# A change to a kernel

A Trainium2 kernel in raw Bass. Each change is traced through the code before it is run; then its result is given, and at the end why.

## The inputs

From the reference program:

~~~python
kernel_name = 'mk_xattn_seq_d2_seqx_r4_2eff22'
~~~

The reference program's inputs, by name, type and shape:

~~~text
x: float32 [64, 256, 256]
ctx_1024: float32 [64, 77, 256]
L0_xattn_trans_W: float32 [512, 256]
L0_xattn_trans_b: float32 [256]
L1_xattn_Wq: float32 [3, 256, 256]
L1_xattn_bq: float32 [3, 256]
L1_xattn_Wk: float32 [3, 256, 256]
L1_xattn_bk: float32 [3, 256]
L1_xattn_Wv: float32 [3, 256, 256]
L1_xattn_bv: float32 [3, 256]
L1_xattn_gamma: float32 [3, 256]
L1_xattn_beta: float32 [3, 256]
L1_xattn_Wff: float32 [3, 256, 256]
L1_xattn_bff: float32 [3, 256]
~~~

## The kernel

This version passes the check below. Parts that the changes do not touch are left out, as marked.

~~~python
from contextlib import ExitStack
import numpy as np
import concourse.bass as bass
from concourse import mybir
ALU = mybir.AluOpType
ACT = mybir.ActivationFunctionType
AX = mybir.AxisListType
F32 = mybir.dt.float32
F32R = mybir.dt.float32r
BF16 = mybir.dt.bfloat16
P = 128
LAYERS = 3
HEADS = 4
EPS = 1e-8
LEAK = 0.2
COL_BQ, COL_BK, COL_GAMMA, COL_BETA, COL_BFF, COL_BT = 0, 1, 2, 3, 4, 5
HEAD_OF_SLOT = [0, 2, 1, 3]
ISSUE_ORDER = [0, 2, 1, 3]
def build_program(nc, x_t, ctx_t, ctx_n, w_align, w_qkvf, columns, bv_row, identity, out_t):
    batches, D, S = x_t.shape
    T_CTX = ctx_n.shape[1]
    DT = D // P
    ST = S // P
    DH = D // HEADS
    ROUNDS = batches // 2
    CTX_PAD = T_CTX + T_CTX % 2
    VH = DH + 1
    assert D == 2 * P and S == 2 * P and DH == 64 and batches % 2 == 0 and T_CTX < P
    CHAINS = range(2)
    with ExitStack() as ctx:
        def sb(name, shape, dt=F32):
            return ctx.enter_context(nc.sbuf_tensor(name, shape, dt))
        def sb2(name, shape, dt=F32):
            return [sb(f"{name}_{c}", shape, dt) for c in "ab"]
        def sem(name):
            return ctx.enter_context(nc.semaphore(name))
        def sem2(name):
            return [sem(f"{name}_{c}") for c in "ab"]
        stage_w = sb("stage_w", [P, 2, 4, D])
        wa_hi = sb("wa_hi", [P, 2 * DT, D], F32R)
        wa_lo = sb("wa_lo", [P, 2 * DT, D], F32R)
# ... lines 42 to 58 left out
        ct_hi = sb2("ct_hi", [P, DT, CTX_PAD], F32R)
        ct_lo = sb2("ct_lo", [P, DT, CTX_PAD], F32R)
        cn = sb2("cn", [P, D])
        c_sum = sb2("c_sum", [P, 1])
# ... lines 63 to 67 left out
        align_pt = sb2("align_pt", [P, S])
        cw = sb2("cw", [P, D])
        th = sb2("th", [P, DT, S])
# ... lines 71 to 77 left out
        keep_k = sb2("keep_k", [P, ST])
        keep_bf = sb2("keep_bf", [P, ST], BF16)
# ... lines 80 to 105 left out
        ps = [ctx.enter_context(nc.psum_tensor(f"ps_{c}", [P, 4, 512], F32)) for c in "ab"]
# ... lines 107 to 109 left out
        w_split = sem("w_split")
        const_rd = sem("const_rd")
        bias_rd = sem("bias_rd")
        pad_rd = sem("pad_rd")
        batch_in = sem2("batch_in")
        out_sent = sem2("out_sent")
        al_sc_mm, al_cw_mm, al_pt_mm, al_x_mm = (sem2(s) for s in ("al_sc_mm", "al_cw_mm", "al_pt_mm", "al_x_mm"))
        nat_mm, q_mm, k_mm, row_mm = (sem2(s) for s in ("nat_mm", "q_mm", "k_mm", "row_mm"))
        va_mm, vb_mm = (sem2(s) for s in ("va_mm", "vb_mm"))
        sc_mm, pt_mm, av_mm, zt_mm, ff_mm = (sem2(s) for s in ("sc_mm", "pt_mm", "av_mm", "zt_mm", "ff_mm"))
        al_e_rd, cw_rd, th_rd = (sem2(s) for s in ("al_e_rd", "cw_rd", "th_rd"))
        nat_rd, q_rd, kraw_rd, p_rd = (sem2(s) for s in ("nat_rd", "q_rd", "kraw_rd", "p_rd"))
        pta_rd, lnt_rd, u_rd = (sem2(s) for s in ("pta_rd", "lnt_rd", "u_rd"))
        x_split, ct_split, csum_rd = (sem2(s) for s in ("x_split", "ct_split", "csum_rd"))
        al_max_rd, al_rs_rd, al_p_rd, al_pt_rd = (sem2(s) for s in ("al_max_rd", "al_rs_rd", "al_p_rd", "al_pt_rd"))
        keepq_rd, keepk_rd, row_rd, none_rd = (sem2(s) for s in ("keepq_rd", "keepk_rd", "row_rd", "none_rd"))
        keepv_rd, vcol_rd, max_rd, ptd_rd = (sem2(s) for s in ("keepv_rd", "vcol_rd", "max_rd", "ptd_rd"))
        rsum_rd, rscale_rd, att_rd, res_rd, bn_rd = (sem2(s) for s in ("rsum_rd", "rscale_rd", "att_rd", "res_rd", "bn_rd"))
        va_rd, vb_rd = (sem2(s) for s in ("va_rd", "vb_rd"))
        mv_rd, var_rd, stde_rd, rstd_rd, z_rd = (sem2(s) for s in ("mv_rd", "var_rd", "stde_rd", "rstd_rd", "z_rd"))
        lnhi_rd, ffl_rd, enc_rd, enchi_rd, final_rd = (sem2(s) for s in ("lnhi_rd", "ffl_rd", "enc_rd", "enchi_rd", "final_rd"))
        lnlo_rd, enclo_rd = (sem2(s) for s in ("lnlo_rd", "enclo_rd"))
        k_rd = [sem2(f"k{m}_rd") for m in range(DT)]
        std_rd = sem2("std_rd")
        def nth(it, l, j=1, per=1):
            return it * (LAYERS * per) + (l * per + j)
        def nth_vb(it, l):
            return it * (LAYERS - 1) + l
        def key_blocks(l):
            return [(0, T_CTX)] if l == 0 else [(s * P, P) for s in range(ST)]
        def bank2(c, b):
            return ps[c][:, b].rearrange("p (m s) -> p m s", m=2)
        BANK_Q, BANK_NATURAL, BANK_ROW = 0, 2, 3
        BANK_K = [[1, 1]] + [[1, 2]] * (LAYERS - 1)
        BANK_VA, BANK_VB, BANK_ZT, BANK_FF = 3, 0, 0, 3
        BANK_OF_TURN = [1, 2, 0, 3]
        BANK_MIX = 1
        BANK_AL_SCORES, BANK_AL_CW = 1, 2
        BANK_AL_X = [2, 0]
        def run_steps(fori, do):
            A, B = 0, 1
            def tail(c, l, it):
                return dict(first=["spread"], keys=["center"], scores_a=["norm", "norm_parts"], values_b=["feed"], turn_a=["leak_a"],
                            turn_b=["leak_b", "encode"]), c, l, it
            def align(c, it):
                return dict(natural=["align_scores"], values_b=["align_turn"],
                            turn_a=["align_out"], turn_b=["align_encode"]), c, 0, it
            def split(c, it):
                return dict(turn_b=["align_split"]), c, 0, it
            def attention(c, l, it, *between):
                head = ["natural", "queries", "keys", "values_a"] if l else ["keys", "natural", "queries", "values_a"]
                def others(name):
                    for places, c2, l2, it2 in between:
                        for other in places.get(name, []):
                            do(other, c2, it2, l2)
                for name in head + ["scores_a", "scores_b", "values_b", "turn_a", "turn_b", "mix"]:
                    do(name, c, it, l)
                    if name == head[0]:
                        others("first")
                    others(name)
            def alone(*groups):
                for places, c, l, it in groups:
                    for names in places.values():
                        for name in names:
                            do(name, c, it, l)
            def chain_round(it_b, it_a, first, last):
                attention(A, 0, it_a, *([] if first else [tail(B, 0, it_b)]))
                if first:
                    alone(tail(A, 0, it_a))
                else:
                    attention(B, 1, it_b, tail(A, 0, it_a))
                attention(A, 1, it_a, *([split(B, it_a)] if first else [tail(B, 1, it_b), split(B, it_a)]))
                if first:
                    alone(tail(A, 1, it_a))
                else:
                    attention(B, 2, it_b, tail(A, 1, it_a))
                coming = [] if last else [split(A, it_a + 1)]
                attention(A, 2, it_a, *([] if first else [tail(B, 2, it_b)]), align(B, it_a), *coming)
                attention(B, 0, it_a, *([tail(A, 2, it_a)] if last else [tail(A, 2, it_a), align(A, it_a + 1)]))
            alone(split(A, 0), align(A, 0))
            chain_round(None, 0, True, False)
            with fori(0, ROUNDS - 2) as it:
                chain_round(it, it + 1, False, False)
            chain_round(ROUNDS - 2, ROUNDS - 1, False, True)
            alone(tail(B, 0, ROUNDS - 1))
            for l in (1, 2):
                attention(B, l, ROUNDS - 1)
                alone(tail(B, l, ROUNDS - 1))
        block = ctx.enter_context(nc.Block())
        W_LOADS = 1 + LAYERS
        @block.sync
        def _(sp):
            def load(c, b):
                sp.dma_start(xt[c][:], x_t[b].rearrange("(k p) s -> p k s", p=P)).then_inc(batch_in[c], 16)
                sp.dma_start(ct[c][:, :, 0:T_CTX], ctx_t[b].rearrange("(k p) s -> p k s", p=P)).then_inc(batch_in[c], 16)
                sp.dma_start(cn[c][0:T_CTX, :], ctx_n[b]).then_inc(batch_in[c], 16)
            sp.dma_start(cols[:], columns).then_inc(const_in, 16)
            sp.dma_start(ident[:], identity).then_inc(const_in, 16)
            sp.dma_start(bv[0:1], bv_row).then_inc(const_in, 16)
            sp.dma_start(bv[32:33], bv_row).then_inc(const_in, 16)
            sp.dma_start(stage_w[:, 0], w_align.rearrange("(k p) n -> p k n", p=P)).then_inc(w_in[0], 16)
            for c in CHAINS:
                load(c, c)
            n = 1
            for l in range(LAYERS):
                for pair in range(2):
                    if n >= 2:
                        sp.wait_ge(w_split, 2 * (n - 1))
                    sp.dma_start(stage_w[:, n % 2].rearrange("p (w k) n -> p w k n", w=2),
                                 w_qkvf[l, 2 * pair:2 * pair + 2].rearrange("w (k p) n -> p w k n", p=P)).then_inc(w_in[n % 2], 16)
                    n += 1
            sp.dma_start(wk0[:], w_qkvf[0, 1].rearrange("(k p) n -> p k n", p=P)).then_inc(wk0_in, 16)
            def next_batch(c, it):
                sp.wait_ge(enc_rd[c], nth(it, 0, DT, DT))
                sp.wait_ge(k_mm[c], nth(it, 0, DT, DT))
                sp.wait_ge(va_mm[c], nth(it, 0))
                load(c, (it + 1) * 2 + c)
            def store(c, it):
                sp.wait_ge(final_rd[c], DT * it + DT)
                sp.dma_start(out_t[it * 2 + c].rearrange("(k p) s -> p k s", p=P), final[c][:]).then_inc(out_sent[c], 16)
            A, B = CHAINS
            next_batch(A, 0)
            store(A, 0)
            next_batch(B, 0)
            with sp.Fori(0, ROUNDS - 2) as it:
                next_batch(A, it + 1)
                store(B, it)
                store(A, it + 1)
                next_batch(B, it + 1)
            store(B, ROUNDS - 2)
            store(A, ROUNDS - 1)
            store(B, ROUNDS - 1)
            for c in CHAINS:
                sp.wait_ge(out_sent[c], 16 * ROUNDS)
        @block.tensor
        def _(pe):
            def three(out, a_hi, a_lo, b_hi, b_lo, first, last):
                pe.matmul(out, a_hi, b_hi, start=first, stop=False)
                pe.matmul(out, a_hi, b_lo, start=False, stop=False)
                return pe.matmul(out, a_lo, b_hi, start=False, stop=last)
            def project(out, l, w, m, hi, lo):
                for k in range(DT):
                    mm = three(out[:, m, :], w_hi[:, l, w, k, m * P:(m + 1) * P], w_lo[:, l, w, k, m * P:(m + 1) * P],
                               hi[:, k, :], lo[:, k, :], k == 0, k == DT - 1)
                return mm
            def align_scores(c, it, l):
                pe.wait_ge(batch_in[c], it * 48 + 48)
                pe.wait_ge(att_rd[c], nth(it, 0, 0, ST))
                for s in range(ST):
                    for k in range(DT):
                        mm = pe.matmul(ps[c][:, BANK_AL_SCORES, s * P:s * P + T_CTX], xt[c][:, k, s * P:(s + 1) * P],
                                       ct[c][:, k, 0:T_CTX], start=k == 0, stop=k == DT - 1)
                mm.then_inc(al_sc_mm[c], 1)
                pe.wait_ge(ct_split[c], 2 * it + 2)
                for k in range(DT):
                    mm = three(ps[c][0:T_CTX, BANK_AL_CW, 0:D], ct_hi[c][:, k, 0:T_CTX], ct_lo[c][:, k, 0:T_CTX],
                               wa_hi[:, DT + k, :], wa_lo[:, DT + k, :], k == 0, k == DT - 1)
                mm.then_inc(al_cw_mm[c], 1)
            def align_turn(c, it, l):
                pe.wait_ge(al_p_rd[c], it + 1)
                for s in range(ST):
                    mm = pe.transpose(ps[c][0:T_CTX, BANK_AL_SCORES, s * P:(s + 1) * P], align_p[c][:, s, :], ident[:])
                mm.then_inc(al_pt_mm[c], 1)
            def align_out(c, it, l):
                pe.wait_ge(x_split[c], 2 * it + 2)
                pe.wait_ge(cw_rd[c], it + 1)
                for m in range(DT):
                    if m == 1:
                        pe.wait_ge(lnt_rd[c], nth(it, 0, 0, DT))
                    for k in range(DT):
                        three(ps[c][:, BANK_AL_X[m], 0:S], wa_hi[:, k, m * P:(m + 1) * P], wa_lo[:, k, m * P:(m + 1) * P],
                              xt_hi[c][:, k, :], xt_lo[c][:, k, :], k == 0, False)
                pe.wait_ge(al_pt_rd[c], it + 1)
                for m in range(DT):
                    pe.matmul(ps[c][:, BANK_AL_X[m], 0:S], cw[c][0:T_CTX, m * P:(m + 1) * P], align_pt[c][0:T_CTX, :],
                              start=False, stop=True).then_inc(al_x_mm[c], 1)
            def natural(c, it, l):
                pe.wait_ge(enc_rd[c], nth(it, l, DT, DT))
                if l == 0:
                    pe.wait_ge(th_rd[c], DT * it + DT)
                else:
                    pe.wait_ge(att_rd[c], nth(it, l, 0, ST))
                for s in range(ST):
                    for m in range(DT):
                        mm = pe.transpose(bank2(c, BANK_NATURAL)[:, s, m * P:(m + 1) * P], enc_t[c][:, m, s * P:(s + 1) * P], ident[:])
                mm.then_inc(nat_mm[c], 1)
            def queries(c, it, l):
                pe.wait_ge(enchi_rd[c], nth(it, l, DT, DT))
                pe.wait_ge(enclo_rd[c], nth(it, l, DT, DT))
                if l > 0:
                    pe.wait_ge(lnt_rd[c], nth(it, l, 0, DT))
                for m in range(DT):
                    mm = project(bank2(c, BANK_Q), l, 0, m, enc_hi[c], enc_lo[c])
                mm.then_inc(q_mm[c], 1)
            def keys(c, it, l):
                def row():
                    pe.wait_ge(u_rd[c], nth(it, l, 0))
                    pe.wait_ge(keepk_rd[c], 2 * nth(it, l))
                    for b, (t, n) in enumerate(key_blocks(l)):
                        mm = pe.matmul(ps[c][:, BANK_ROW, t:t + n], keep_bf[c][0:n, b:b + 1].broadcast_to([n, P]), ident_bf[0:n, 0:n],
                                       start=True, stop=True)
                    mm.then_inc(row_mm[c], 1)
                if l == 0:
                    pe.wait_ge(al_pt_rd[c], it + 1)
                    for m in range(DT):
                        for k in range(DT):
                            mm = pe.matmul(bank2(c, BANK_K[l][m])[:, m, 0:T_CTX], wk0[:, k, m * P:(m + 1) * P], ct[c][:, k, 0:T_CTX],
                                           start=k == 0, stop=k == DT - 1)
                        mm.then_inc(k_mm[c], 1)
                    row()
                else:
                    project(bank2(c, BANK_K[l][0]), l, 1, 0, enc_hi[c], enc_lo[c]).then_inc(k_mm[c], 1)
                    row()
                    pe.wait_ge(nat_rd[c], nth(it, l))
                    project(bank2(c, BANK_K[l][1]), l, 1, 1, enc_hi[c], enc_lo[c]).then_inc(k_mm[c], 1)
            def value_block(c, l, b, bank, half_of_bank):
                t, n = key_blocks(l)[b]
# ... lines 327 to 331 left out
                return pe.matmul(out, ones_r[:, 0:n], bv_split[:, l, :], start=False, stop=True)
            def values_a(c, it, l):
                pe.wait_ge(row_rd[c], nth(it, l))
                value_block(c, l, 0, BANK_VA, 0).then_inc(va_mm[c], 1)
            def values_b(c, it, l):
                if l > 0:
                    pe.wait_ge(p_rd[c], nth(it, l, 2, 2 * HEADS))
                    value_block(c, l, 1, BANK_VB, 0).then_inc(vb_mm[c], 1)
            def scores(c, it, l, s):
                n = T_CTX if l == 0 else S
                for j in ISSUE_ORDER:
                    h = HEAD_OF_SLOT[j]
                    if s == 0 and h % 2 == 0:
                        pe.wait_ge(q_rd[c], nth(it, l, h // 2 + 1, DT))
                        pe.wait_ge(k_rd[h // 2][c], nth(it, l))
                    rows = slice(DH * (h % 2), DH * (h % 2) + DH)
                    mm = pe.matmul(bank2(c, 2 * s + j // 2)[:, j % 2, 0:n], qt[c][rows, h // 2, s * P:(s + 1) * P],
                                   kt[c][rows, h // 2, 0:n], start=True, stop=True)
                    if j % 2 == 1:
                        mm.then_inc(sc_mm[c], 1)
            def scores_a(c, it, l):
                pe.wait_ge(q_rd[c], nth(it, l, DT, DT))
                pe.wait_ge(kraw_rd[c], nth(it, l, 1, DT))
                scores(c, it, l, 0)
            def scores_b(c, it, l):
                pe.wait_ge(nat_rd[c], nth(it, l))
                pe.wait_ge(kraw_rd[c], nth(it, l, DT, DT))
                pe.wait_ge(va_rd[c], nth(it, l))
                scores(c, it, l, 1)
            def turn(c, it, l, slots):
                for j in slots:
# ... lines 363 to 365 left out
                    for b, (t, n) in enumerate(key_blocks(l)):
                        for s in range(ST):
                            mm = pe.transpose(bank2(c, BANK_OF_TURN[j])[0:n, b, s * P:(s + 1) * P], prob[c][:, s, j, t:t + n], ident[:])
                    mm.then_inc(pt_mm[c], 1)
            def turn_a(c, it, l):
                turn(c, it, l, (0, 1))
            def turn_b(c, it, l):
                turn(c, it, l, (2, 3))
            def mix(c, it, l):
                pe.wait_ge(vcol_rd[c], nth(it, l))
                pe.wait_ge(va_rd[c], nth(it, l))
# ... lines 377 to 379 left out
                for s in range(ST):
                    for j in range(HEADS):
# ... lines 382 to 384 left out
                        for b, (t, n) in enumerate(blocks):
                            mm = pe.matmul(ps[c][:, BANK_MIX + s, h * VH:(h + 1) * VH], prob_t[c][0:n, j, b, s * P:(s + 1) * P],
                                           v[c][0:n, b, h, :], start=b == 0, stop=b == len(blocks) - 1)
                    mm.then_inc(av_mm[c], 1)
            def norm(c, it, l):
                for s in range(ST):
                    pe.wait_ge(z_rd[c], nth(it, l, s + 1, ST))
                    for m in range(DT):
                        mm = pe.transpose(bank2(c, BANK_ZT)[:, m, s * P:(s + 1) * P], z[c][:, s, m * P:(m + 1) * P], ident[:])
                mm.then_inc(zt_mm[c], 1)
            def feed(c, it, l):
                pe.wait_ge(lnhi_rd[c], nth(it, l, DT, DT))
                pe.wait_ge(lnlo_rd[c], nth(it, l, DT, DT))
                for m in range(DT):
                    mm = project(bank2(c, BANK_FF), l, 3, m, ln_hi[c], ln_lo[c])
                mm.then_inc(ff_mm[c], 1)
            steps = dict(align_scores=align_scores, align_turn=align_turn, align_out=align_out,
                         natural=natural, queries=queries, keys=keys, values_a=values_a, values_b=values_b, scores_a=scores_a,
                         scores_b=scores_b, turn_a=turn_a, turn_b=turn_b, mix=mix,
                         norm=norm, feed=feed)
            pe.wait_ge(const_in, 64)
            pe.wait_ge(const_rd, 4)
            pe.wait_ge(bias_rd, 3)
            pe.wait_ge(w_split, 2 * (1 + 2 * LAYERS))
            pe.wait_ge(wk0_in, 16)
            run_steps(pe.Fori, lambda name, c, it, l: steps[name](c, it, l) if name in steps else None)
        @block.scalar
        def _(act):
            def col(kind, l, m):
                return cols[:, kind, l, m:m + 1]
            def align_scores(c, it, l):
                act.wait_ge(al_max_rd[c], it + 1)
                for s in range(ST):
                    act.activation(align_e[c][:, s, :], ps[c][:, BANK_AL_SCORES, s * P:s * P + T_CTX], ACT.Exp,
                                   bias=align_nmax[c][:, s:s + 1], accum_out=align_sum[c][:, s:s + 1]).then_inc(al_e_rd[c], 1)
                act.wait_ge(al_cw_mm[c], it + 1)
                act.activation(cw[c][0:T_CTX, :], ps[c][0:T_CTX, BANK_AL_CW, 0:D], ACT.Copy).then_inc(cw_rd[c], 1)
            def enc_high(c, it, l):
                for m in range(DT):
                    act.wait_ge(enc_rd[c], nth(it, l, m + 1, DT))
                    act.activation(enc_hi[c][:, m, :], enc_t[c][:, m, :], ACT.Copy).then_inc(enchi_rd[c], 1)
            def align_out(c, it, l):
                for m in range(DT):
                    act.wait_ge(al_x_mm[c], DT * it + m + 1)
                    act.activation(th[c][:, m, :], ps[c][:, BANK_AL_X[m], 0:S], ACT.Tanh, bias=col(COL_BT, 0, m)).then_inc(th_rd[c], 1)
            def align_encode(c, it, l):
                enc_high(c, it, 0)
            def natural(c, it, l):
                act.wait_ge(nat_mm[c], nth(it, l))
                for s in range(ST):
                    ins = act.activation(enc_n[c][:, s, :], bank2(c, BANK_NATURAL)[:, s, :], ACT.Copy, accum_out=enc_sum[c][:, s:s + 1])
                ins.then_inc(nat_rd[c], 1)
            def queries(c, it, l):
                for m in range(DT):
                    act.wait_ge(q_mm[c], nth(it, l))
                    act.activation(qt[c][:, m, :], bank2(c, BANK_Q)[:, m, :], ACT.Relu, bias=bq_scaled[:, l, m:m + 1],
                                   scale=float(DH) ** -0.5).then_inc(q_rd[c], 1)
            def keys(c, it, l):
                n = T_CTX if l == 0 else S
                act.wait_ge(row_mm[c], nth(it, l))
                for m in range(DT):
                    act.wait_ge(k_rd[m][c], nth(it, l, 0))
                act.activation(keep_row[c][:, 0:n], ps[c][:, BANK_ROW, 0:n], ACT.Copy, accum_out=any_keep[c][:]).then_inc(row_rd[c], 1)
                for m in range(DT):
                    act.wait_ge(k_mm[c], nth(it, l, m + 1 if l else DT, DT))
                    act.activation(kt_raw[c][:, m, 0:n], bank2(c, BANK_K[l][m])[:, m, 0:n], ACT.Relu, bias=col(COL_BK, l, m)
                                   ).then_inc(kraw_rd[c], 1)
            def values_a(c, it, l):
                n = key_blocks(l)[0][1]
                act.wait_ge(keepv_rd[c], nth(it, l))
                act.wait_ge(va_mm[c], nth(it, l))
                act.activation(v[c][0:n, 0, :, 0:DH], bank2(c, BANK_VA)[0:n, 0, :].rearrange("p (h d) -> p h d", h=HEADS), ACT.Relu,
                               scale=keep_v[c][0:n, 0:1]).then_inc(va_rd[c], 1)
# ... lines 458 to 464 left out
            def scores_a(c, it, l):
                exps(c, it, l, 0, (0,))
            def scores_b(c, it, l):
                exps(c, it, l, 0, (1, 2, 3))
            def values_b(c, it, l):
                exps(c, it, l, 1, range(HEADS))
            def turn(c, it, l, j):
                n, nb = (T_CTX, 1) if l == 0 else (P, ST)
                act.wait_ge(pt_mm[c], nth(it, l, j + 1, HEADS))
                act.activation(prob_t[c][0:n, j, 0:nb, :], bank2(c, BANK_OF_TURN[j])[0:n, 0:nb, :], ACT.Copy).then_inc(pta_rd[c], 1)
            def turn_a(c, it, l):
                turn(c, it, l, 0)
            def turn_b(c, it, l):
                turn(c, it, l, 2)
            def norm(c, it, l):
                act.wait_ge(zt_mm[c], nth(it, l))
                for m in range(DT):
                    act.activation(ln_t[c][:, m, :], bank2(c, BANK_ZT)[:, m, :], ACT.Identity, bias=col(COL_BETA, l, m),
                                   scale=col(COL_GAMMA, l, m)).then_inc(lnt_rd[c], 1)
            def encode(c, it, l):
                if l < LAYERS - 1:
                    enc_high(c, it, l + 1)
            def align_split(c, it, l):
                act.wait_ge(batch_in[c], it * 48 + 48)
                act.wait_ge(al_x_mm[c], DT * it)
                act.activation(xt_hi[c][:], xt[c][:], ACT.Copy).then_inc(x_split[c], 1)
            def feed(c, it, l):
                act.wait_ge(ff_mm[c], nth(it, l))
                for m in range(DT):
                    ins = act.activation(ff[c][:, m, :], bank2(c, BANK_FF)[:, m, :], ACT.Identity, bias=col(COL_BFF, l, m))
                ins.then_inc(u_rd[c], 1)
            steps = dict(align_split=align_split, align_scores=align_scores, align_out=align_out, align_encode=align_encode, natural=natural, keys=keys, queries=queries,
                         values_a=values_a, scores_a=scores_a, scores_b=scores_b, values_b=values_b, turn_a=turn_a, turn_b=turn_b, norm=norm, feed=feed, encode=encode)
            act.wait_ge(const_in, 64)
            act.wait_ge(const_rd, 4)
            run_steps(act.Fori, lambda name, c, it, l: steps[name](c, it, l) if name in steps else None)
        @block.gpsimd
        def _(pool):
            def spread(c, it, l):
                pool.wait_ge(var_rd[c], nth(it, l, 2, ST))
                pool.tensor_tensor(std[c][:], var[c][:], half[:], ALU.pow).then_inc(std_rd[c], 1)
            def align_split(c, it, l):
                pool.wait_ge(x_split[c], 2 * it + 1)
                pool.tensor_tensor(xt_lo[c][:], xt[c][:], xt_hi[c][:].bitcast(F32), ALU.subtract).then_inc(x_split[c], 1)
            def keys(c, it, l):
                n = T_CTX if l == 0 else S
                pool.wait_ge(kraw_rd[c], nth(it, l, 2, DT))
                pool.wait_ge(row_rd[c], nth(it, l))
                pool.tensor_tensor(kt[c][:, 1, 0:n], kt_raw[c][:, 1, 0:n], keep_row[c][:, 0:n], ALU.mult).then_inc(k_rd[1][c], 1)
            def enc_low(c, it, l):
                for m in range(DT):
                    pool.wait_ge(enchi_rd[c], nth(it, l, m + 1, DT))
                    pool.tensor_tensor(enc_lo[c][:, m, :], enc_t[c][:, m, :], enc_hi[c][:, m, :].bitcast(F32), ALU.subtract
                                       ).then_inc(enclo_rd[c], 1)
            def encode(c, it, l):
                last = l == LAYERS - 1
                if last:
                    pool.wait_ge(out_sent[c], 16 * it)
                for m in range(DT):
                    pool.wait_ge(ffl_rd[c], nth(it, l, m + 1, DT))
                    pool.tensor_tensor((final if last else enc_t)[c][:, m, :], ff[c][:, m, :], ln_t[c][:, m, :], ALU.add
                                       ).then_inc((final_rd if last else enc_rd)[c], 1)
                if not last:
                    enc_low(c, it, l + 1)
            def align_out(c, it, l):
                for m in range(DT):
                    pool.wait_ge(th_rd[c], DT * it + m + 1)
                    pool.tensor_tensor(enc_t[c][:, m, :], th[c][:, m, :], xt[c][:, m, :], ALU.add).then_inc(enc_rd[c], 1)
            def align_encode(c, it, l):
                enc_low(c, it, 0)
            pool.wait_ge(const_rd, 4)
            steps = dict(keys=keys, spread=spread, encode=encode, align_split=align_split, align_out=align_out, align_encode=align_encode)
            run_steps(pool.Fori, lambda name, c, it, l: steps[name](c, it, l) if name in steps else None)
        @block.vector
        def _(dve):
# ... lines 540 to 546 left out
            dve.tensor_copy(ident_bf[:], ident[:]).then_inc(const_rd, 1)
            dve.tensor_scalar(bq_scaled[:], cols[:, COL_BQ], float(DH) ** -0.5, None, ALU.mult).then_inc(const_rd, 1)
            dve.wait_ge(bias_rd, 1)
            dve.tensor_copy(ones_r[:], ones_f[:]).then_inc(const_rd, 1)
# ... lines 551 to 560 left out
                dve.tensor_copy(hi, stage_w[:, n % 2]).then_inc(w_split, 1)
                dve.wait_ge(w_split, 2 * n + 1)
                dve.tensor_tensor(lo, stage_w[:, n % 2], hi.bitcast(F32), ALU.subtract).then_inc(w_split, 1)
            def align_split(c, it, l):
                dve.wait_ge(batch_in[c], it * 48 + 48)
                dve.wait_ge(pad_rd, 6)
                if not (isinstance(it, int) and it == 0):
                    dve.wait_ge(va_mm[c], nth(it, 0) - LAYERS)
                dve.tensor_copy(ct_hi[c][:, :, 0:T_CTX], ct[c][:, :, 0:T_CTX]).then_inc(ct_split[c], 1)
                dve.tensor_reduce(c_sum[c][0:T_CTX], cn[c][0:T_CTX, :], AX.X, ALU.add).then_inc(csum_rd[c], 1)
                dve.wait_ge(ct_split[c], 2 * it + 1)
                dve.tensor_tensor(ct_lo[c][:, :, 0:T_CTX], ct[c][:, :, 0:T_CTX], ct_hi[c][:, :, 0:T_CTX].bitcast(F32),
                                  ALU.subtract).then_inc(ct_split[c], 1)
            def align_scores(c, it, l):
                dve.wait_ge(csum_rd[c], it + 1)
                for out in (keep_bf, keep_k):
                    dve.tensor_scalar(out[c][0:T_CTX, 0:1], c_sum[c][0:T_CTX], 0.0, None, ALU.not_equal).then_inc(keepk_rd[c], 1)
                dve.wait_ge(al_sc_mm[c], it + 1)
                dve.tensor_reduce(align_nmax[c][:], ps[c][:, BANK_AL_SCORES, 0:S].rearrange("p (s t) -> p s t", s=ST)[:, :, 0:T_CTX], AX.X,
                                  ALU.max, negate=True).then_inc(al_max_rd[c], 1)
                dve.wait_ge(al_e_rd[c], 2 * it + 2)
                dve.reciprocal(align_rsum[c][:], align_sum[c][:]).then_inc(al_rs_rd[c], 1)
                dve.wait_ge(al_rs_rd[c], it + 1)
                dve.tensor_tensor(align_p[c][:], align_e[c][:], align_rsum[c][:].unsqueeze(2).broadcast_to([P, ST, T_CTX]),
                                  ALU.mult).then_inc(al_p_rd[c], 1)
            def align_turn(c, it, l):
                dve.wait_ge(al_pt_mm[c], it + 1)
                dve.tensor_copy(align_pt[c][0:T_CTX, :], ps[c][0:T_CTX, BANK_AL_SCORES, 0:S]).then_inc(al_pt_rd[c], 1)
            def natural(c, it, l):
                dve.wait_ge(nat_rd[c], nth(it, l))
                if l > 0:
                    for out in (keep_bf, keep_k):
                        dve.tensor_scalar(out[c][:], enc_sum[c][:], 0.0, None, ALU.not_equal).then_inc(keepk_rd[c], 1)
                dve.tensor_scalar(keep_q[c][:], enc_sum[c][:], 0.0, None, ALU.not_equal).then_inc(keepq_rd[c], 1)
            def keys(c, it, l):
                n, nb, keys = (T_CTX, 1, T_CTX) if l == 0 else (P, ST, S)
                dve.wait_ge(keepk_rd[c], 2 * nth(it, l))
                dve.wait_ge(row_rd[c], nth(it, l))
                dve.tensor_scalar(none_keep[c][:], any_keep[c][:], 0.0, None, ALU.is_equal).then_inc(none_rd[c], 1)
                dve.wait_ge(kraw_rd[c], nth(it, l, 1, DT))
                dve.tensor_tensor(kt[c][:, 0, 0:keys], kt_raw[c][:, 0, 0:keys], keep_row[c][:, 0:keys], ALU.mult).then_inc(k_rd[0][c], 1)
                dve.wait_ge(none_rd[c], nth(it, l))
                dve.tensor_scalar(keep_v[c][0:n, 0:nb], keep_k[c][0:n, 0:nb], none_keep[c][0:n, 0:1], None,
# ... lines 604 to 607 left out
            def maxes(c, it, l, bank):
                n = T_CTX if l == 0 else S
                dve.wait_ge(sc_mm[c], nth(it, l, bank + 1, 2 * ST))
                dve.tensor_reduce(nmax[c][:, bank // 2, 2 * (bank % 2):2 * (bank % 2) + 2], bank2(c, bank)[:, :, 0:n],
                                  AX.X, ALU.max, negate=True).then_inc(max_rd[c], 1)
            def scores_a(c, it, l):
                maxes(c, it, l, 0)
                maxes(c, it, l, 1)
            def scores_b(c, it, l):
                maxes(c, it, l, 2)
            def values_b(c, it, l):
                maxes(c, it, l, 3)
                if l > 0:
                    dve.wait_ge(vb_mm[c], nth_vb(it, l))
                    dve.tensor_scalar(v[c][:, 1, :, 0:DH], bank2(c, BANK_VB)[:, 0, :].rearrange("p (h d) -> p h d", h=HEADS),
                                      keep_v[c][:, 1:2], 0.0, ALU.mult, ALU.max).then_inc(vb_rd[c], 1)
            def turn(c, it, l, j):
                n, nb = (T_CTX, 1) if l == 0 else (P, ST)
                dve.wait_ge(pt_mm[c], nth(it, l, j + 1, HEADS))
                dve.tensor_copy(prob_t[c][0:n, j, 0:nb, :], bank2(c, BANK_OF_TURN[j])[0:n, 0:nb, :]).then_inc(ptd_rd[c], 1)
            def turn_a(c, it, l):
                turn(c, it, l, 1)
            def turn_b(c, it, l):
                turn(c, it, l, 3)
            def stats(c, it, l, s):
                dve.wait_ge(res_rd[c], nth(it, l, s + 1, ST))
                dve.bn_stats(bn[c][:, s, :], res[c][:, s, :]).then_inc(bn_rd[c], 1)
            def variance(c, it, l, s):
                dve.wait_ge(mv_rd[c], nth(it, l, s + 1, ST))
                dve.tensor_scalar(var[c][:, s:s + 1], mv[c][:, s, 1:2], D / (D - 1.0), None, ALU.mult).then_inc(var_rd[c], 1)
            def mix(c, it, l):
                att_h = att[c][:].rearrange("p s (h d) -> p s h d", h=HEADS)
                def mixed(s):
                    return ps[c][:, BANK_MIX + s, 0:HEADS * VH].rearrange("p (h d) -> p h d", h=HEADS)
                def denominators(s):
                    dve.wait_ge(av_mm[c], nth(it, l, s + 1, ST))
                    dve.reciprocal(rsum[c][:, s], mixed(s)[:, :, DH]).then_inc(rsum_rd[c], 1)
                def factors(s):
                    dve.wait_ge(rsum_rd[c], nth(it, l, s + 1, ST))
                    dve.tensor_scalar(rscale[c][:, s], rsum[c][:, s], keep_q[c][:, s:s + 1], None, ALU.mult).then_inc(rscale_rd[c], 1)
                def attended(s):
                    dve.wait_ge(rscale_rd[c], nth(it, l, s + 1, ST))
                    dve.tensor_tensor(att_h[:, s], mixed(s)[:, :, 0:DH], rscale[c][:, s].unsqueeze(2).broadcast_to([P, HEADS, DH]),
                                      ALU.mult).then_inc(att_rd[c], 1)
                def add_input(s):
                    dve.wait_ge(att_rd[c], nth(it, l, s + 1, ST))
                    dve.tensor_tensor(res[c][:, s, :], att[c][:, s, :], enc_n[c][:, s, :], ALU.add).then_inc(res_rd[c], 1)
# ... lines 655 to 666 left out
            def spread(c, it, l):
                stats(c, it, l, 1)
                dve.wait_ge(bn_rd[c], nth(it, l, 2, ST))
                variance(c, it, l, 0)
                dve.bn_aggr(mv[c][:, 1, :], bn[c][:, 1, :]).then_inc(mv_rd[c], 1)
                variance(c, it, l, 1)
            def center(c, it, l):
                dve.wait_ge(std_rd[c], nth(it, l))
                dve.tensor_scalar(std_eps[c][:], std[c][:], EPS, None, ALU.add).then_inc(stde_rd[c], 1)
                dve.wait_ge(stde_rd[c], nth(it, l))
                dve.reciprocal(rstd[c][:], std_eps[c][:]).then_inc(rstd_rd[c], 1)
                dve.wait_ge(rstd_rd[c], nth(it, l))
                for s in range(ST):
                    dve.tensor_scalar(z[c][:, s, :], res[c][:, s, :], mv[c][:, s, 0:1], rstd[c][:, s:s + 1], ALU.subtract,
                                      ALU.mult).then_inc(z_rd[c], 1)
            def norm_parts(c, it, l):
                for m in range(DT):
                    dve.wait_ge(lnt_rd[c], nth(it, l, m + 1, DT))
                    dve.tensor_copy(ln_hi[c][:, m, :], ln_t[c][:, m, :]).then_inc(lnhi_rd[c], 1)
                    dve.wait_ge(lnhi_rd[c], nth(it, l, m + 1, DT))
                    dve.tensor_tensor(ln_lo[c][:, m, :], ln_t[c][:, m, :], ln_hi[c][:, m, :].bitcast(F32), ALU.subtract
                                      ).then_inc(lnlo_rd[c], 1)
            def leak(c, it, l, m):
                dve.wait_ge(u_rd[c], nth(it, l))
                dve.scalar_tensor_tensor(ff[c][:, m, :], ff[c][:, m, :], LEAK, ff[c][:, m, :], ALU.mult, ALU.max).then_inc(ffl_rd[c], 1)
            def leak_a(c, it, l):
                leak(c, it, l, 0)
            def leak_b(c, it, l):
                leak(c, it, l, 1)
            steps = dict(align_split=align_split, align_scores=align_scores, align_turn=align_turn,
                         natural=natural, keys=keys, spread=spread, values_b=values_b, scores_a=scores_a,
                         scores_b=scores_b, turn_a=turn_a, turn_b=turn_b, mix=mix,
                         center=center, norm_parts=norm_parts, leak_a=leak_a, leak_b=leak_b)
            run_steps(dve.Fori, lambda name, c, it, l: steps[name](c, it, l) if name in steps else None)
def columns_of(vectors):
    n, layers, d = vectors.shape
    return np.ascontiguousarray(vectors.reshape(n, layers, d // P, P).transpose(3, 0, 1, 2))
def kernel(**inputs):
# ... lines 705 to 720 left out
    aps = [nc.dram_tensor(f"in_{n}", x.shape, mybir.dt.from_np(x.dtype), kind="ExternalInput").ap() for n, x in arrays.items()]
    b, s, d = a["x"].shape
    out = nc.dram_tensor("out_t", (b, d, s), F32, kind="ExternalOutput").ap()
# ... lines 724 to 727 left out
~~~

## The check

Each version is built for the chip and then run in the instruction-level simulator with its race detector on. The run must end, and the outputs must be finite and agree with the reference within bounds. A version can fail by a data race, a semaphore race, a deadlock, NaN or inf, wrong values, a read of memory that it has not written, or a refusal by the build. The simulator fills memory that was never written with NaN and refuses most reads of bytes that still belong to an earlier tile.

## Change 1, to the kernel above

~~~diff
--- before.py
+++ after.py
@@ -113,7 +113,7 @@
         pad_rd = sem("pad_rd")
         batch_in = sem2("batch_in")
         out_sent = sem2("out_sent")
-        al_sc_mm, al_cw_mm, al_pt_mm, al_x_mm = (sem2(s) for s in ("al_sc_mm", "al_cw_mm", "al_pt_mm", "al_x_mm"))
+        al_sc_mm, al_pt_mm, al_x_mm = (sem2(s) for s in ("al_sc_mm", "al_pt_mm", "al_x_mm"))
         nat_mm, q_mm, k_mm, row_mm = (sem2(s) for s in ("nat_mm", "q_mm", "k_mm", "row_mm"))
         va_mm, vb_mm = (sem2(s) for s in ("va_mm", "vb_mm"))
         sc_mm, pt_mm, av_mm, zt_mm, ff_mm = (sem2(s) for s in ("sc_mm", "pt_mm", "av_mm", "zt_mm", "ff_mm"))
@@ -133,6 +133,10 @@
         std_rd = sem2("std_rd")
         def nth(it, l, j=1, per=1):
             return it * (LAYERS * per) + (l * per + j)
+        def first_batch(it):
+            return isinstance(it, int) and it == 0
+        def last_batch(it):
+            return isinstance(it, int) and it == ROUNDS - 1
         def nth_vb(it, l):
             return it * (LAYERS - 1) + l
         def key_blocks(l):
@@ -144,27 +148,33 @@
         BANK_VA, BANK_VB, BANK_ZT, BANK_FF = 3, 0, 0, 3
         BANK_OF_TURN = [1, 2, 0, 3]
         BANK_MIX = 1
-        BANK_AL_SCORES, BANK_AL_CW = 1, 2
+        BANK_AL_SCORES = 1
         BANK_AL_X = [2, 0]
+        AL_CW = slice(D, 2 * D)
         def run_steps(fori, do):
             A, B = 0, 1
             def tail(c, l, it):
-                return dict(first=["spread"], keys=["center"], scores_a=["norm", "norm_parts"], values_b=["feed"], turn_a=["leak_a"],
-                            turn_b=["leak_b", "encode"]), c, l, it
-            def align(c, it):
-                return dict(natural=["align_scores"], values_b=["align_turn"],
-                            turn_a=["align_out"], turn_b=["align_encode"]), c, 0, it
+                late = dict(turn_b=["leak_b", "encode"]) if l < LAYERS - 1 else dict(turn_b=["leak_b"], mix=["encode"])
+                return dict(first=["spread"], keys=["center"], scores_a=["norm", "norm_parts"], values_b=["feed"],
+                            turn_a=["leak_a"], **late), c, l, it
             def split(c, it):
                 return dict(turn_b=["align_split"]), c, 0, it
+            def align_a(it):
+                return dict(queries=["align_scores"], values_a=["align_probs"], scores_b=["align_turn", "align_x"],
+                            values_b=["align_out"], turn_b=["align_encode"]), A, 0, it
+            def align_b_attention(it):
+                return dict(values_a=["align_split"], scores_b=["align_scores"], values_b=["align_probs"],
+                            turn_a=["align_turn"]), B, 0, it
+            def align_b_output(it):
+                return dict(scores_b=["align_x"], values_b=["align_out"], turn_b=["align_encode"]), B, 0, it
             def attention(c, l, it, *between):
-                head = ["natural", "queries", "keys", "values_a"] if l else ["keys", "natural", "queries", "values_a"]
                 def others(name):
                     for places, c2, l2, it2 in between:
                         for other in places.get(name, []):
                             do(other, c2, it2, l2)
-                for name in head + ["scores_a", "scores_b", "values_b", "turn_a", "turn_b", "mix"]:
+                for name in ["natural", "queries", "keys", "values_a", "scores_a", "scores_b", "values_b", "turn_a", "turn_b", "mix"]:
                     do(name, c, it, l)
-                    if name == head[0]:
+                    if name == "natural":
                         others("first")
                     others(name)
             def alone(*groups):
@@ -173,20 +183,20 @@
                         for name in names:
                             do(name, c, it, l)
             def chain_round(it_b, it_a, first, last):
-                attention(A, 0, it_a, *([] if first else [tail(B, 0, it_b)]))
+                attention(A, 0, it_a, *([] if first else [tail(B, 0, it_b)]), align_b_attention(it_a))
                 if first:
                     alone(tail(A, 0, it_a))
                 else:
                     attention(B, 1, it_b, tail(A, 0, it_a))
-                attention(A, 1, it_a, *([split(B, it_a)] if first else [tail(B, 1, it_b), split(B, it_a)]))
+                attention(A, 1, it_a, *([] if first else [tail(B, 1, it_b)]))
                 if first:
                     alone(tail(A, 1, it_a))
                 else:
                     attention(B, 2, it_b, tail(A, 1, it_a))
-                coming = [] if last else [split(A, it_a + 1)]
-                attention(A, 2, it_a, *([] if first else [tail(B, 2, it_b)]), align(B, it_a), *coming)
-                attention(B, 0, it_a, *([tail(A, 2, it_a)] if last else [tail(A, 2, it_a), align(A, it_a + 1)]))
-            alone(split(A, 0), align(A, 0))
+                attention(A, 2, it_a, *([] if first else [tail(B, 2, it_b)]), align_b_output(it_a),
+                          *([] if last else [split(A, it_a + 1)]))
+                attention(B, 0, it_a, tail(A, 2, it_a), *([] if last else [align_a(it_a + 1)]))
+            alone(split(A, 0), align_a(0))
             chain_round(None, 0, True, False)
             with fori(0, ROUNDS - 2) as it:
                 chain_round(it, it + 1, False, False)
@@ -229,13 +239,13 @@
                 sp.dma_start(out_t[it * 2 + c].rearrange("(k p) s -> p k s", p=P), final[c][:]).then_inc(out_sent[c], 16)
             A, B = CHAINS
             next_batch(A, 0)
+            next_batch(B, 0)
             store(A, 0)
-            next_batch(B, 0)
             with sp.Fori(0, ROUNDS - 2) as it:
                 next_batch(A, it + 1)
                 store(B, it)
+                next_batch(B, it + 1)
                 store(A, it + 1)
-                next_batch(B, it + 1)
             store(B, ROUNDS - 2)
             store(A, ROUNDS - 1)
             store(B, ROUNDS - 1)
@@ -254,34 +264,35 @@
                 return mm
             def align_scores(c, it, l):
                 pe.wait_ge(batch_in[c], it * 48 + 48)
-                pe.wait_ge(att_rd[c], nth(it, 0, 0, ST))
+                pe.wait_ge(ct_split[c], 2 * it + 2)
+                pe.wait_ge(att_rd[c], nth(it, 0, 0, ST) - (0 if c == 0 or first_batch(it) else ST * (LAYERS - 1)))
+                for k in range(DT):
+                    three(ps[c][0:T_CTX, BANK_AL_SCORES, AL_CW], ct_hi[c][:, k, 0:T_CTX], ct_lo[c][:, k, 0:T_CTX],
+                          wa_hi[:, DT + k, :], wa_lo[:, DT + k, :], k == 0, k == DT - 1)
                 for s in range(ST):
                     for k in range(DT):
                         mm = pe.matmul(ps[c][:, BANK_AL_SCORES, s * P:s * P + T_CTX], xt[c][:, k, s * P:(s + 1) * P],
                                        ct[c][:, k, 0:T_CTX], start=k == 0, stop=k == DT - 1)
                 mm.then_inc(al_sc_mm[c], 1)
-                pe.wait_ge(ct_split[c], 2 * it + 2)
-                for k in range(DT):
-                    mm = three(ps[c][0:T_CTX, BANK_AL_CW, 0:D], ct_hi[c][:, k, 0:T_CTX], ct_lo[c][:, k, 0:T_CTX],
-                               wa_hi[:, DT + k, :], wa_lo[:, DT + k, :], k == 0, k == DT - 1)
-                mm.then_inc(al_cw_mm[c], 1)
             def align_turn(c, it, l):
                 pe.wait_ge(al_p_rd[c], it + 1)
+                pe.wait_ge(cw_rd[c], it + 1)
                 for s in range(ST):
                     mm = pe.transpose(ps[c][0:T_CTX, BANK_AL_SCORES, s * P:(s + 1) * P], align_p[c][:, s, :], ident[:])
                 mm.then_inc(al_pt_mm[c], 1)
-            def align_out(c, it, l):
+            def align_x(c, it, l):
                 pe.wait_ge(x_split[c], 2 * it + 2)
-                pe.wait_ge(cw_rd[c], it + 1)
+                pe.wait_ge(att_rd[c], nth(it, 0, 0, ST))
                 for m in range(DT):
                     if m == 1:
                         pe.wait_ge(lnt_rd[c], nth(it, 0, 0, DT))
                     for k in range(DT):
-                        three(ps[c][:, BANK_AL_X[m], 0:S], wa_hi[:, k, m * P:(m + 1) * P], wa_lo[:, k, m * P:(m + 1) * P],
+                        three(bank2(c, BANK_AL_X[m])[:, m, :], wa_hi[:, k, m * P:(m + 1) * P], wa_lo[:, k, m * P:(m + 1) * P],
                               xt_hi[c][:, k, :], xt_lo[c][:, k, :], k == 0, False)
+            def align_out(c, it, l):
                 pe.wait_ge(al_pt_rd[c], it + 1)
                 for m in range(DT):
-                    pe.matmul(ps[c][:, BANK_AL_X[m], 0:S], cw[c][0:T_CTX, m * P:(m + 1) * P], align_pt[c][0:T_CTX, :],
+                    pe.matmul(bank2(c, BANK_AL_X[m])[:, m, :], cw[c][0:T_CTX, m * P:(m + 1) * P], align_pt[c][0:T_CTX, :],
                               start=False, stop=True).then_inc(al_x_mm[c], 1)
             def natural(c, it, l):
                 pe.wait_ge(enc_rd[c], nth(it, l, DT, DT))
@@ -296,8 +307,7 @@
             def queries(c, it, l):
                 pe.wait_ge(enchi_rd[c], nth(it, l, DT, DT))
                 pe.wait_ge(enclo_rd[c], nth(it, l, DT, DT))
-                if l > 0:
-                    pe.wait_ge(lnt_rd[c], nth(it, l, 0, DT))
+                pe.wait_ge(lnt_rd[c], nth(it, l, 0, DT))
                 for m in range(DT):
                     mm = project(bank2(c, BANK_Q), l, 0, m, enc_hi[c], enc_lo[c])
                 mm.then_inc(q_mm[c], 1)
@@ -309,8 +319,11 @@
                         mm = pe.matmul(ps[c][:, BANK_ROW, t:t + n], keep_bf[c][0:n, b:b + 1].broadcast_to([n, P]), ident_bf[0:n, 0:n],
                                        start=True, stop=True)
                     mm.then_inc(row_mm[c], 1)
+                if c == 0 and l == 0:
+                    pe.wait_ge(al_pt_rd[c], it + 1)
+                if c == 1 and l == 1 and not last_batch(it):
+                    pe.wait_ge(al_pt_rd[c], it + 2)
                 if l == 0:
-                    pe.wait_ge(al_pt_rd[c], it + 1)
                     for m in range(DT):
                         for k in range(DT):
                             mm = pe.matmul(bank2(c, BANK_K[l][m])[:, m, 0:T_CTX], wk0[:, k, m * P:(m + 1) * P], ct[c][:, k, 0:T_CTX],
@@ -398,7 +411,7 @@
                 for m in range(DT):
                     mm = project(bank2(c, BANK_FF), l, 3, m, ln_hi[c], ln_lo[c])
                 mm.then_inc(ff_mm[c], 1)
-            steps = dict(align_scores=align_scores, align_turn=align_turn, align_out=align_out,
+            steps = dict(align_scores=align_scores, align_turn=align_turn, align_x=align_x, align_out=align_out,
                          natural=natural, queries=queries, keys=keys, values_a=values_a, values_b=values_b, scores_a=scores_a,
                          scores_b=scores_b, turn_a=turn_a, turn_b=turn_b, mix=mix,
                          norm=norm, feed=feed)
@@ -412,13 +425,12 @@
         def _(act):
             def col(kind, l, m):
                 return cols[:, kind, l, m:m + 1]
-            def align_scores(c, it, l):
+            def align_probs(c, it, l):
                 act.wait_ge(al_max_rd[c], it + 1)
                 for s in range(ST):
                     act.activation(align_e[c][:, s, :], ps[c][:, BANK_AL_SCORES, s * P:s * P + T_CTX], ACT.Exp,
                                    bias=align_nmax[c][:, s:s + 1], accum_out=align_sum[c][:, s:s + 1]).then_inc(al_e_rd[c], 1)
-                act.wait_ge(al_cw_mm[c], it + 1)
-                act.activation(cw[c][0:T_CTX, :], ps[c][0:T_CTX, BANK_AL_CW, 0:D], ACT.Copy).then_inc(cw_rd[c], 1)
+                act.activation(cw[c][0:T_CTX, :], ps[c][0:T_CTX, BANK_AL_SCORES, AL_CW], ACT.Copy).then_inc(cw_rd[c], 1)
             def enc_high(c, it, l):
                 for m in range(DT):
                     act.wait_ge(enc_rd[c], nth(it, l, m + 1, DT))
@@ -426,7 +438,7 @@
             def align_out(c, it, l):
                 for m in range(DT):
                     act.wait_ge(al_x_mm[c], DT * it + m + 1)
-                    act.activation(th[c][:, m, :], ps[c][:, BANK_AL_X[m], 0:S], ACT.Tanh, bias=col(COL_BT, 0, m)).then_inc(th_rd[c], 1)
+                    act.activation(th[c][:, m, :], bank2(c, BANK_AL_X[m])[:, m, :], ACT.Tanh, bias=col(COL_BT, 0, m)).then_inc(th_rd[c], 1)
             def align_encode(c, it, l):
                 enc_high(c, it, 0)
             def natural(c, it, l):
@@ -493,7 +505,7 @@
                 for m in range(DT):
                     ins = act.activation(ff[c][:, m, :], bank2(c, BANK_FF)[:, m, :], ACT.Identity, bias=col(COL_BFF, l, m))
                 ins.then_inc(u_rd[c], 1)
-            steps = dict(align_split=align_split, align_scores=align_scores, align_out=align_out, align_encode=align_encode, natural=natural, keys=keys, queries=queries,
+            steps = dict(align_split=align_split, align_probs=align_probs, align_out=align_out, align_encode=align_encode, natural=natural, keys=keys, queries=queries,
                          values_a=values_a, scores_a=scores_a, scores_b=scores_b, values_b=values_b, turn_a=turn_a, turn_b=turn_b, norm=norm, feed=feed, encode=encode)
             act.wait_ge(const_in, 64)
             act.wait_ge(const_rd, 4)
@@ -564,17 +576,14 @@
             def align_split(c, it, l):
                 dve.wait_ge(batch_in[c], it * 48 + 48)
                 dve.wait_ge(pad_rd, 6)
-                if not (isinstance(it, int) and it == 0):
+                if not first_batch(it):
                     dve.wait_ge(va_mm[c], nth(it, 0) - LAYERS)
                 dve.tensor_copy(ct_hi[c][:, :, 0:T_CTX], ct[c][:, :, 0:T_CTX]).then_inc(ct_split[c], 1)
                 dve.tensor_reduce(c_sum[c][0:T_CTX], cn[c][0:T_CTX, :], AX.X, ALU.add).then_inc(csum_rd[c], 1)
                 dve.wait_ge(ct_split[c], 2 * it + 1)
                 dve.tensor_tensor(ct_lo[c][:, :, 0:T_CTX], ct[c][:, :, 0:T_CTX], ct_hi[c][:, :, 0:T_CTX].bitcast(F32),
                                   ALU.subtract).then_inc(ct_split[c], 1)
-            def align_scores(c, it, l):
-                dve.wait_ge(csum_rd[c], it + 1)
-                for out in (keep_bf, keep_k):
-                    dve.tensor_scalar(out[c][0:T_CTX, 0:1], c_sum[c][0:T_CTX], 0.0, None, ALU.not_equal).then_inc(keepk_rd[c], 1)
+            def align_probs(c, it, l):
                 dve.wait_ge(al_sc_mm[c], it + 1)
                 dve.tensor_reduce(align_nmax[c][:], ps[c][:, BANK_AL_SCORES, 0:S].rearrange("p (s t) -> p s t", s=ST)[:, :, 0:T_CTX], AX.X,
                                   ALU.max, negate=True).then_inc(al_max_rd[c], 1)
@@ -583,6 +592,10 @@
                 dve.wait_ge(al_rs_rd[c], it + 1)
                 dve.tensor_tensor(align_p[c][:], align_e[c][:], align_rsum[c][:].unsqueeze(2).broadcast_to([P, ST, T_CTX]),
                                   ALU.mult).then_inc(al_p_rd[c], 1)
+            def align_out(c, it, l):
+                dve.wait_ge(csum_rd[c], it + 1)
+                for out in (keep_bf, keep_k):
+                    dve.tensor_scalar(out[c][0:T_CTX, 0:1], c_sum[c][0:T_CTX], 0.0, None, ALU.not_equal).then_inc(keepk_rd[c], 1)
             def align_turn(c, it, l):
                 dve.wait_ge(al_pt_mm[c], it + 1)
                 dve.tensor_copy(align_pt[c][0:T_CTX, :], ps[c][0:T_CTX, BANK_AL_SCORES, 0:S]).then_inc(al_pt_rd[c], 1)
@@ -693,7 +706,7 @@
                 leak(c, it, l, 0)
             def leak_b(c, it, l):
                 leak(c, it, l, 1)
-            steps = dict(align_split=align_split, align_scores=align_scores, align_turn=align_turn,
+            steps = dict(align_split=align_split, align_probs=align_probs, align_turn=align_turn, align_out=align_out,
                          natural=natural, keys=keys, spread=spread, values_b=values_b, scores_a=scores_a,
                          scores_b=scores_b, turn_a=turn_a, turn_b=turn_b, mix=mix,
                          center=center, norm_parts=norm_parts, leak_a=leak_a, leak_b=leak_b)
~~~

### Trace

1. The hunks, in order.
- Semaphores: `al_cw_mm` is dropped; helpers `first_batch`, `last_batch` are added.
- Banks: `BANK_AL_CW` goes; `AL_CW` is columns 256:512 of bank 1.
- `run_steps`: the last layer's `encode` moves to `mix`; alignment splits into `align_a`, `align_b_attention`, `align_b_output`; layer 0 now runs natural, queries, keys on every engine.
- `chain_round`: B's split, scores, probs and turn for batch i go into `attention(A, 0, i)`, its x and out into `attention(A, 2, i)`.
- SP: `next_batch(B, ·)` moves ahead of `store(A, ·)`.
- PE: `align_scores` writes CW, then scores, into bank 1 with a new `att_rd` count; `align_turn` gains `cw_rd`; `align_x` and `align_out` use half m of banks 2 and 0; `queries` always waits `lnt_rd`; `keys` gets new `al_pt_rd` waits.
- ACT: `align_probs` reads CW from bank 1; `align_out` reads half m.
- DVE: the `keep_bf`/`keep_k` writes move to `align_out`; `align_probs` keeps the softmax.

2. A round i now has six phases: P1 att(A,0,i), P2 att(B,1,i−1), P3 att(A,1,i), P4 att(B,2,i−1), P5 att(A,2,i), P6 att(B,0,i). Can SP stall the engines? `next_batch(B, i)` needs `va_mm[B]` at 3i+1, raised early in P6 of round i, and its load is first wanted in P1 of round i+1. `store(A, i)` needs `final_rd`, raised after `mix` in P6, which needs `out_sent[A]` at 16i from the previous store. `store(B, i)` needs P5 of round i+1 and follows `next_batch(A, i+1)` from P1. Each wait points backwards in time, so there is no cycle.

3. CW and scores share bank 1. Do the later `start=True` matmuls spoil CW? The Trainium skill, "PSUM — Partial Sum Buffer", says a first matmul clears bits over the bank and leaves data, and that matmuls complete in program order. The CW group is closed before the scores start in columns 0:256, so its data stands and `al_sc_mm` covers it. DVE's max reads the bank after `al_sc_mm`; ACT reads after `act.wait_ge(al_max_rd[c], it + 1)`; PE's transposes wait `al_p_rd` and `cw_rd`. The three engines take the bank in turn.

4. B's bank 1 in P1. For i=1 the wait is `att_rd[B]` ≥ 6−4 = 2; for i=2 it is 8. That is both `attended` reads of mix(B,0,i−1), the last users of banks 1 and 2. Tail(B,0) uses banks 0 and 3 only. The next writer is keys(B,1,i−1) into `BANK_K[1][0]` = 1, behind `al_pt_rd[c], it + 2` = i+1, the DVE copy for batch i. At it = ROUNDS−2 the count ROUNDS is reached; at ROUNDS−1 the wait is skipped, as no alignment follows. For i=0 the count is 0.

5. `align_x` and `align_out`. Bank 2 is freed by `att_rd` ≥ 6·it (mix of layer 2), bank 0 by `lnt_rd` ≥ 6·it (norm of layer 2, placed earlier at `scores_a`). The groups stay open until `align_out`. Between them PE runs the other chain's `values_b` and this chain's `feed` into bank 3, so no `start=True` lands in banks 2 or 0 of the chain. ACT reads bank 2 after count 1 while PE writes bank 0, a different bank.

6. Moved keep writes. `c_sum` is written in `align_split` and read behind `csum_rd` ≥ it+1. The increments of `keepk_rd` still come in the order layer 0, 1, 2, giving 2, 4, 6 per batch as `2 * nth(it, l)` expects. PE's earlier read of `keep_bf` is covered by DVE's `row_rd` wait in keys(·,2); the `keep_k` read reaches DVE through `keepv_rd`, `va_rd`, `sc_mm`. Lines 604 to 607 of DVE `keys` are left out.

7. Layer 0 in the new order, PE side up to `keys`. `natural` waits `th_rd` ≥ 2it+2, which frees banks 2 and 0 for itself and for `queries`. `keys` writes bank 1: for A behind `al_pt_rd` ≥ it+1, for B behind the `att_rd` wait already passed in `align_x`. `row` waits `u_rd` ≥ 3it for bank 3. These hold.

8. Layer 0, `scores_a`. `BANK_K[0]` is [1, 1], so ACT makes two reads of bank 1: m=0 from columns 0:T_CTX raising `kraw_rd` to 1, and m=1 from columns 256:256+T_CTX raising it to 2 (chain A, it=0). What does PE know when it next writes bank 1?
- `scores_a` waits `q_rd` ≥ 2 and `pe.wait_ge(kraw_rd[c], nth(it, l, 1, DT))`, which is 1.
- j=0, h=0: waits `q_rd` ≥ 1 and `k_rd[0]` ≥ 1, writes bank 0.
- j=2, h=1: `h % 2 == 0` is false, so no wait; it writes `bank2(c, 1)[:, 0, 0:n]` on all 128 partitions.
- j=1, h=2: only here comes `k_rd[1]`, which Pool raises after `kraw_rd` ≥ 2.

9. Does another chain of waits cover the m=1 read before j=2? `k_rd[0]` comes from DVE, which waited `keepk_rd`, `row_rd` and `kraw_rd` ≥ 1. `values_a` waits `row_rd`, raised by an ACT instruction that precedes both reads. In the old order ACT ran keys, natural, queries, so the activation raising `q_rd` to 2 stood behind both reads of bank 1. Now ACT runs natural, queries, keys, and `q_rd` ≥ 2 is reached before either read. The steps placed between, `center`, `align_split` and `align_probs`, have no PE part; in P6 `align_scores(A)` comes before keys and waits on A's semaphores. Part of `value_block` is left out; its printed line has no wait. On the printed lines, the j=2 matmul into bank 1 is unordered against ACT's m=1 read of bank 1.

10. Do disjoint columns excuse it? The same page states that a TensorE write and a ScalarE read on one bank and quadrant collide even at different columns. The kernel itself guards by bank: layers 1 and 2 put m=1 in bank 2, and layer 0 waits `k_mm` at DT before its first read. The two are also close in time: after `kraw_rd` = 1, ACT starts the m=1 read while DVE does one multiply and PE issues two matmuls. The unordered pair first occurs in `attention(A, 0, 0)` and again in every layer 0 of both chains.

11. The late `encode`. Pool runs it after the chain's own `align_out` and waits `ffl_rd`. The next writes of `ln_t` and `ff` come a phase later, and the path to them runs through Pool's following `keys` instruction, so it leans on Pool's order. That is at most a possible fault, and it falls after step 8.

12. Weighing. No deadlock, build refusal or unwritten read appeared, and the opening `alone(split(A, 0), align_a(0))` closes by steps 3, 5 and 6. The first fault is the missing order between ACT's read of the upper half of bank 1 and PE's j=2 scores matmul into its lower half, absent on every schedule from the first attention on. The bytes differ, so values would survive if only addresses were compared; that is the remaining chance of a pass. The forecast is a PSUM bank conflict reported as a data race.

Verdict before the run: it fails with a data race (chance of passing: 12 in 100).

### Result

The version failed with a data race.

~~~text
PsumBankConflict: PSUM bank conflict (core 0): PE WRITE(ps_a) and the earlier Activation READ(ps_a) both use PSUM bank 1, partitions 0-31, and nothing orders them: the earlier instruction is Activation instruction #15 and engine PE is only synchronized with Activation instructions through #14.
Prior Instruction I-2786 : ACT Activation wait:S[k_mm_a]>=2 out=[dt.float32@kt_raw_a_set+256:[[512, 128], [1, 77]]] in=[dt.float32@ps_a_set+768:[[2048, 128], [1, 77]], dt.float32@cols_set+7:[[36, 128], [1, 1]], 1, 0] func=ActivationFunctionType.Relu  update:S[kraw_rd_a]++1
Current Instruction I-254 :  PE Matmult out=[dt.float32@ps_a_set+512:[[2048, 128], [1, 77]]] in=[dt.float32@kt_a_set+32768:[[512, 64], [1, 77]], dt.float32@qt_a_set+32768:[[512, 64], [1, 128]]] start_tensor_calc=True stop_tensor_calc=True tile_size=(64, 128) tile_position=(64, 0) 
~~~

## Trying a fix

Steps 8 and 9 found it. The current PE Matmult is the j=2, h=1 write at `ps_a_set+512`; Activation #15 is the m=1 read at +768, which raises `kraw_rd_a` to 2. Layer 0's `scores_a` must wait for that second count; later layers need only the first.

~~~diff
--- before.py
+++ after.py
@@ -365,5 +365,5 @@
             def scores_a(c, it, l):
                 pe.wait_ge(q_rd[c], nth(it, l, DT, DT))
-                pe.wait_ge(kraw_rd[c], nth(it, l, 1, DT))
+                pe.wait_ge(kraw_rd[c], nth(it, l, 1 if l else DT, DT))
                 scores(c, it, l, 0)
             def scores_b(c, it, l):
~~~

Layer 0 now waits for 6·it+2, after both ACT reads of bank 1, before any scores matmul; layers 1 and 2 keep their count. Both reads depend only on `k_mm`, `row_mm` and earlier work, already issued by PE, so no cycle arises. Banks 0, 2 and 3 have their own waits. The remaining risk is a second fault in the moved alignment or the late `encode`, though the printed waits cover their reuse. Chance of passing: 88 in 100.

The patched version passed the check.

The run confirms that layer 0's wait for the second `kraw_rd` count removes the reported conflict, and that no further fault shows in the check; the patched version was not run on a chip. The patch cures the fault. Because the wait stands before j=0, it also gives up the overlap of ACT's m=1 read with the j=0 matmul into bank 0. The printed `scores_b` already waits for `DT` counts.

## Why change 1 failed

The rule that decides it is in the Trainium skill, "PSUM — Partial Sum Buffer": two engines on one bank and quadrant must be ordered even at disjoint columns.

In the passing kernel ACT ran keys before queries, so PE's wait for `q_rd` lay behind both reads; the change removed that cover.

A chip would be harmed whenever the two overlap: the page gives error 1004 and mostly wrong data for the reader (not run).

The trace in hindsight. Steps 8 and 9 decided it.

Step 11's "a phase later" is false: the late `encode` falls in P6 (A) or P5 (B), and the next `ln_t` and `ff` writes in P2 or P1, two phases on. The patched version keeps that late `encode`, and the check accepts it.

Step 7's `att_rd` guard for B is 0 at it=0; there the `al_pt_rd` wait in `align_out` frees bank 1.

Step 9 rested on the left-out part of `value_block`; the failing run shows that no covering wait stands there. Step 6's `keepv_rd` link rested on left-out lines of DVE `keys`.

To carry over. When a change reorders steps in a raw Bass kernel, list for each access to a PSUM bank and quadrant the reads and writes there by other engines, and check that waits order each such pair; here that means a wait that reaches the last read before the write. A wait on an unrelated semaphore may have covered it only through the old order.
